# A change to a kernel

A Trainium2 kernel in raw Bass. Each change is traced through the code before it is run; then its result is given, and at the end why.

## The inputs

The reference program's inputs, by name, type and shape:

~~~text
x: float32 [3125, 128]
src: int32 [103125]
dst: int32 [103125]
edge_attr_32: float32 [103125, 32]
L0_gnn_Wq: float32 [256, 128]
L0_gnn_bq: float32 [256]
L0_gnn_Wk: float32 [256, 128]
L0_gnn_bk: float32 [256]
L0_gnn_Wv: float32 [256, 128]
L0_gnn_bv: float32 [256]
L0_gnn_We: float32 [256, 32]
L0_gnn_Wskip: float32 [128, 128]
L0_gnn_bskip: float32 [128]
L0_gnn_ln1_g: float32 [128]
L0_gnn_ln1_b: float32 [128]
L0_gnn_W1: float32 [256, 128]
L0_gnn_b1: float32 [256]
L0_gnn_W2: float32 [128, 256]
L0_gnn_b2: float32 [128]
L0_gnn_ln2_g: float32 [128]
L0_gnn_ln2_b: float32 [128]
L1_gnn_W0: float32 [128, 256]
L1_gnn_as0: float32 [4, 64]
L1_gnn_ad0: float32 [4, 64]
L1_gnn_b0: float32 [256]
L1_gnn_W1: float32 [256, 256]
L1_gnn_as1: float32 [4, 64]
L1_gnn_ad1: float32 [4, 64]
L1_gnn_b1: float32 [256]
L1_gnn_W2: float32 [256, 128]
L1_gnn_as2: float32 [4, 32]
L1_gnn_ad2: float32 [4, 32]
L1_gnn_b2: float32 [128]
L2_gnn_base_w_src: float32 [128, 128]
L2_gnn_spline_w_src: float32 [128, 128, 11]
L2_gnn_base_w_dst: float32 [128, 128]
L2_gnn_spline_w_dst: float32 [128, 128, 11]
L2_gnn_double_attn: float32 [1, 4, 32]
L2_gnn_bias: float32 [128]
L2_gnn_prelu_a: float32 []
L3_gnn_Wq: float32 [4, 128, 32]
L3_gnn_Wk: float32 [4, 128, 32]
L3_gnn_Wv: float32 [4, 128, 32]
~~~

## The kernel

This version passes the check below. Parts that the changes do not touch are left out, as marked.

~~~python
from contextlib import ExitStack
import numpy as np
import concourse.bass as bass
from concourse import mybir
F32 = mybir.dt.float32
I32 = mybir.dt.int32
BF16 = mybir.dt.bfloat16
ALU = mybir.AluOpType
ACT = mybir.ActivationFunctionType
X = mybir.AxisListType.X
P = 128
N = 3125
E = 103125
# ... lines 14 to 17 left out
G = 5
NG = NB // G
# ... lines 20 to 34 left out
QK = 4
# ... lines 36 to 39 left out
HALO = GE + 2
# ... lines 41 to 50 left out
    def sb(self, name, shape, dt=F32, stack=None):
        return (stack or self.keep).enter_context(self.nc.sbuf_tensor(name, shape, dt))
    def dram(self, name, shape, dt=F32):
        return self.nc.dram_tensor(name, shape, dt, kind="Internal").ap()
class Phase:
# ... lines 56 to 65 left out
    def sb(self, name, shape, dt=F32):
        return self.stack.enter_context(self.nc.sbuf_tensor(f"{self.name}_{name}", shape, dt))
    def ps(self, name, shape, dt=F32):
        return self.stack.enter_context(self.nc.psum_tensor(f"{self.name}_{name}", shape, dt))
    def close(self):
# ... lines 71 to 74 left out
        first = 0
        for i in range(1, len(numbers) + 1):
            if i == len(numbers) or numbers[i] != numbers[i - 1] + 1:
                self.nc.gpsimd.sem_clear(range(numbers[first], numbers[i - 1] + 1))
                first = i
# ... lines 80 to 83 left out
        self.eng, self.sem, self.steps, self.k, self.base, self.first = eng, sem, steps, 0, 0, steps is None
# ... lines 85 to 96 left out
    def link(self, ins):
        self.k += 1
        ins.then_inc(self.sem, 1)
        self.eng.wait_ge(self.sem, self.base + self.k)
# ... lines 101 to 105 left out
def reuse(eng, sem, i, per_step=1):
    if not (isinstance(i, int) and i == 0):
        eng.wait_ge(sem, i * per_step)
def behind(eng, sem, value):
    if not (isinstance(value, int) and value <= 0):
        eng.wait_ge(sem, value)
def bcast(ap, shape, axis):
    return ap.unsqueeze(axis).to_broadcast(shape)
def prepare(c, T, x_in, heads_in, dst_rows, pairs, W, table, spare):
# ... lines 115 to 126 left out
    before = ph.sb("before", [NB, 1])
# ... lines 128 to 134 left out
    S = ph.sb("S", [P, NB + 1])
# ... lines 136 to 150 left out
    gp = ph.sb("gp", [P, QK, HALO, 2], I32)
# ... lines 152 to 161 left out
    pt = ph.ps("pt", [P, 8, 512])
# ... lines 163 to 167 left out
    with nc.Block() as block:
        @block.gpsimd
        def _(g):
# ... lines 171 to 191 left out
        def _(sp):
# ... lines 193 to 201 left out
            rows = d_pen.rearrange("(k q u) e -> u q k e", k=QK, u=2)
            for u in range(2):
                sp.dma_start(rows[u], penf[:, :, u * P:u * P + P + 1]).then_inc(s("pen_out"), 16)
# ... lines 205 to 221 left out
        def _(pe):
# ... lines 223 to 225 left out
            pe.transpose(pt[:, 7, 0:NB], beginB[:], T.ident[0:NB, 0:NB]).then_inc(s("begin_ps"), 1)
            for i in range(3):
                node_in.tensor(pe, i)
            for n, (tag, of) in enumerate((("relf", relf), ("srcf", srcf), ("later", later))):
                pe.wait_ge(s(tag), 1)
                for u in range(2):
                    bank = 5 + (2 * n + u) % 3
# ... lines 233 to 245 left out
        def _(v):
# ... lines 247 to 300 left out
            v.nop(nofuse=True).then_inc(s("meta"), 1)
# ... lines 302 to 311 left out
            v.tensor_copy(srcf[:], gp[:, :, 1:GE + 1, 0]).then_inc(s("srcf"), 1)
# ... lines 313 to 353 left out
        def _(a):
# ... lines 355 to 378 left out
def message_pass(c, T, name, kind, H, C, W, F, table, nd, acc, attr=None, att=None, ring=None, own_to=None):
# ... lines 380 to 446 left out
    with nc.Block() as block:
        @block.gpsimd
        def _(gp):
            for ch in range(NCH):
                r = ch % RING
                gp.wait_ge(s("ix"), ch + 1)
                for g in range(SIZES[ch]):
                    if ch >= RING:
                        gp.wait_ge(s("scat"), BASE[ch - RING] + g + 1)
# ... lines 456 to 463 left out
        def _(sp):
            def landed(ch):
                for g in range(SIZES[ch]):
                    sp.wait_ge(s(f"got{ch % RING * GC + g}"), 32 * (ch // RING) + 32)
                sp.nop(nofuse=True).then_inc(s("chunk_in"), 1)
# ... lines 469 to 473 left out
            def attributes(ch, r, g):
                n = BASE[ch] + g
                first = sp.value_load(T.e0[0:1, bass.ds(n, 1)], min_val=0, max_val=E)
# ... lines 477 to 552 left out
        def _(v):
# ... lines 554 to 614 left out
            def messages(i, r, g):
# ... lines 616 to 619 left out
                rows = ring[:, r, 2 * g:2 * g + 2, :]
                if gatv2:
                    rows = rows.rearrange("p u (h c) -> p u h c", h=H)
# ... lines 623 to 628 left out
                v.tensor_tensor(val, val, bcast(w, [P, 2, H, C + 1], 3), ALU.mult).then_inc(s("msg"), 1)
# ... lines 630 to 637 left out
            def shrink_sums(ch):
# ... lines 639 to 645 left out
                else:
                    here = acc[:, bass.ds(block_of, 1), :].rearrange("p o (h c) -> p (o h) c", h=H)
                    v.tensor_tensor(here, here, bcast(shrink[:], [P, H, F // H], 2), ALU.mult).then_inc(s("shrunk"), 1)
                v.wait_ge(s("shrunk"), ch + 1)
            def node_maxima(ch, r, at):
# ... lines 651 to 706 left out
                if at == 7:
# ... lines 708 to 710 left out
                    if gat:
                        v.tensor_tensor(low_own[:], own[:], maxima, ALU.subtract).then_inc(s("low"), 1)
                    v.tensor_tensor(low[:], base, maxima, ALU.subtract).then_inc(s("low"), 1)
                    v.tensor_tensor(delta[:], by_head(runs[:, 0, 0:HT])[:, :, 0], by_head(maxima[0:1])[:, :, 0],
                                    ALU.subtract).then_inc(s("delta"), 1)
# ... lines 716 to 791 left out
        def _(pe):
# ... lines 793 to 829 left out
            def scatter(i, r, g):
# ... lines 831 to 841 left out
                for u in range(2):
                    rows = msgs[:, m % 2, u, :] if conv else ring[:, r, 2 * g + u, W - F:W]
                    last = pe.matmul(sc_ps[:, m % SCB, 0:F], which[:, u, :], rows, start=(u == 0), stop=(u == 1))
                last.then_inc(s("scat"), 1)
            def node_maxima(ch, r, at):
                if at == 0:
# ... lines 848 to 855 left out
                    pe.transpose(mx_ps[0:HT, V_T:V_T + P], lg[:, r if conv else 0, :], T.ident[:]).then_inc(s("v_T"), 1)
                if at == 2:
# ... lines 858 to 860 left out
                    pe.transpose(row_of(1), bwd[:, 0:1], T.ident[0:HT, 0:HT]).then_inc(s("rows_T"), 1)
# ... lines 862 to 867 left out
                if at == 6:
                    pe.wait_ge(s("whole"), ch + 1)
                    pe.nop(nofuse=True)
                    pe.transpose(mx_ps[:, WHOLE:WHOLE + HT], whole[:], T.ident[0:HT, 0:HT]).then_inc(s("whole_T"), 1)
# ... lines 872 to 876 left out
            def all_maximum(ch, at):
                if at == 0:
                    pe.wait_ge(s("by_v"), ch + 1)
                    pe.nop(nofuse=True)
                    pe.transpose(mx_ps[0:1, 0:P], top1[:], T.ident[:]).then_inc(s("v_T"), 1)
# ... lines 882 to 906 left out
        def _(a):
# ... lines 908 to 934 left out
            def widened(n):
# ... lines 936 to 939 left out
                a.copy(ohT[:, n % 2], turned[:, n // RG % RB, n % RG]).then_inc(s("ohT"), 1)
            def indices(ch, r):
                a.copy(ixb[:, r, 0:2 * SIZES[ch]], T.src[:, bass.ds(2 * BASE[ch], 2 * SIZES[ch])]).then_inc(s("ix"), 1)
            def tile_passes(ch):
                a.copy(pen[:], T.pen[0:HT, bass.ds(ch, 1), :].rearrange("p o e -> p (o e)")).then_inc(s("passes"), 1)
# ... lines 945 to 947 left out
            def weights(ch, r):
# ... lines 949 to 958 left out
                if gatv2:
                    a.activation(ring[:, r, 0:ct, :].rearrange("p t (h c) -> p t h c", h=H)[:, :, :, C],
                                 lg[:, 0, 0:H * ct].rearrange("p (t h) -> p t h", h=H), ACT.Exp,
                                 bias=T.level[:, ch, 0:1]).then_inc(s("p"), 1)
# ... lines 963 to 996 left out
class Dense:
    def __init__(self, c, T, name, acc=None, ph=None, pt=None):
        self.c, self.T, self.nc = c, T, c.nc
        self.ph = ph or Phase(c, name)
        self.s, self.sb = self.ph.sem, self.ph.sb
        self.pt = self.ph.ps("pt", [P, 8, 512]) if pt is None else pt
        self.small = self.sb("small", [P, 3, G])
        self.cen = self.sb("cen", [P, G, P])
        self.stats = self.sb("stats", [P, G, 6])
        self.mv = self.sb("mv", [P, G, 2])
# ... lines 1007 to 1011 left out
    def norm_vector(self, v, ch, i, src, out, tag, relu=False, gain=None, shift=None):
        s, small, cen, stats, mv = self.s, self.small, self.cen, self.stats, self.mv
# ... lines 1014 to 1016 left out
        v.nop(nofuse=True)
# ... lines 1018 to 1020 left out
        v.tensor_scalar(small[:, 1, :], mv[:, :, 1], LN_EPS, None, ALU.add).then_inc(s(f"{tag}_var"), 1)
# ... lines 1022 to 1028 left out
        for j in range(G):
            rstd = small[:, 2, j:j + 1]
            if gain is None:
                last = v.tensor_scalar(out[:, j, :], cen[:, j, :], rstd, 0.0, ALU.mult, ALU.max)
            else:
                last = v.scalar_tensor_tensor(out[:, j, :], cen[:, j, :], rstd, shift[:], ALU.mult, ALU.add)
# ... lines 1035 to 1040 left out
class NodeIn:
    def __init__(self, c, T, ph, pt, W, table, spare):
        self.d = Dense(c, T, "in", ph=ph, pt=pt)
        self.T, self.W, self.s, self.pt, self.table = T, W, ph.sem, pt, table
        sb = ph.sb
# ... lines 1046 to 1051 left out
    def weights(self, sp):
        for t, w in ((self.wq, "L0_Wq"), (self.bq, "L0_bq"), (self.kx, "L0_kx")):
            sp.dma_start(t[:], self.W[w]).then_inc(self.s("weights_in"), 16)
    def td_part(self, i, j):
        return self.T.nd322[:, i * G:(i + 1) * G, j * 322:(j + 1) * 322]
    def widen_vector(self, v):
        v.wait_ge(self.s("weights_in"), 48)
        v.tensor_copy(self.bq_wide, bcast(self.bq[:], [P, 2, P], 2)).then_inc(self.s("bq_wide"), 1)
    def fold_tensor(self, pe):
        s, pt = self.s, self.pt
        pe.wait_ge(s("weights_in"), 48)
# ... lines 1063 to 1069 left out
        s, pt = self.s, self.pt
# ... lines 1071 to 1073 left out
    def norm(self, v, ch, i):
        s, d = self.s, self.d
        if i > 1:
            v.wait_ge(s(f"h_out{i % 2}"), 16 * (i // 2))
            v.wait_ge(s("hT_ps"), i - 1)
        d.norm_vector(v, ch, i, d.group(self.T.xs, i), self.h[:, i % 2], "ln").then_inc(s("h"), 1)
    def td_vector(self, v, i):
# ... lines 1081 to 1084 left out
        v.tensor_tensor(self.rest[:, i % 2], self.pt[:, 0:G, 0:322], bcast(self.b[:], [P, G, 322], 1), ALU.add
                        ).then_inc(s("td"), 1)
    def gpsimd(self, gp, i):
        s = self.s
        rest = self.rest[:, i % 2]
        gp.wait_ge(s("td_first"), i + 1)
        gp.tensor_tensor(rest, rest, self.td_part(i, 0), ALU.subtract).then_inc(s("td_rest"), 1)
        gp.wait_ge(s("td_second"), i + 1)
        gp.tensor_tensor(self.td_part(i, 2), rest, self.td_part(i, 1), ALU.subtract).then_inc(s("td_third"), 1)
    def tensor(self, pe, i):
        s, pt = self.s, self.pt
# ... lines 1096 to 1100 left out
        for j in range(G):
            last = pe.transpose(pt[:, j, 0:P], self.h[:, i % 2, j, :], self.T.ident[:])
        last.then_inc(s("hT_ps"), 1)
        pe.wait_ge(s("hT"), i + 1)
        for j in range(G):
            last = pe.matmul(pt[:, j, 0:322], self.T.hs[:, i * G + j, :], self.m[:], start=True, stop=True)
# ... lines 1107 to 1112 left out
    def turned_scalar(self, a, i):
        s, pt = self.s, self.pt
        a.wait_ge(s("hT_ps"), i + 1)
        a.copy(self.T.hs[:, i * G:(i + 1) * G, :], pt[:, 0:G, 0:P]).then_inc(s("hT"), 1)
    def first_scalar(self, a, i):
        s = self.s
        a.wait_ge(s("td"), i + 1)
        a.copy(self.td_part(i, 0), self.rest[:, i % 2]).then_inc(s("td_first"), 1)
    def second_scalar(self, a, i):
        s = self.s
        a.wait_ge(s("td_rest"), i + 1)
        a.copy(self.td_part(i, 1), self.rest[:, i % 2]).then_inc(s("td_second"), 1)
def project_weights(v, s, w, HC, a_src, a_dst, prod, heads=4):
    parts = w.shape[1]
    for side, vec in enumerate((a_src, a_dst)):
        v.tensor_tensor(prod[:, side], w[:, :, 0:HC], bcast(vec[:], [P, parts, HC], 1), ALU.mult
                        ).then_inc(s("w_prod"), 1)
    v.wait_ge(s("w_prod"), 2)
    for side in range(2):
        v.tensor_reduce(w[:, :, HC + side * heads:HC + (side + 1) * heads],
                        prod[:, side].rearrange("p m (h c) -> p m h c", h=heads), X, ALU.add).then_inc(s("w_full"), 1)
def in_three(eng, sem, parts, x, rest, base=0):
    eng.tensor_copy(parts(0), x).then_inc(sem, 1)
    eng.wait_ge(sem, base + 1)
    eng.tensor_tensor(rest, x, parts(0), ALU.subtract).then_inc(sem, 1)
# ... lines 1138 to 1140 left out
    eng.tensor_tensor(rest, rest, parts(1), ALU.subtract).then_inc(sem, 1)
    eng.wait_ge(sem, base + 4)
    eng.tensor_copy(parts(2), rest).then_inc(sem, 1)
def own_logits(v, s, T, ab, own8):
    v.tensor_tensor(own8[:, :, 4:8], ab[:, :, 0:4], ab[:, :, 4:8], ALU.add).then_inc(s("own_sum"), 1)
    v.tensor_copy(own8[:, :, 0:4], ab[:, :, 4:8])
    v.wait_ge(s("own_sum"), 1)
    v.scalar_tensor_tensor(own8[:, :, 4:8], own8[:, :, 4:8], NEG_SLOPE, own8[:, :, 4:8], ALU.mult, ALU.max
                           ).then_inc(s("own_sum"), 1)
    v.wait_ge(s("own_sum"), 2)
    split = T.nd24[:].rearrange("p b (k j) -> p b k j", j=3)
    in_three(v, s("own_parts"), lambda j: split[:, :, :, j], own8[:], ab[:])
def node_after_conv(c, T, W, acc, table):
    H, C, HC = 2, 160, 256
    ph = Phase(c, "conv_out")
    s, sb = ph.sem, ph.sb
    pt = ph.ps("pt", [P, 8, 512])
    acc = acc.rearrange("p b (h c) -> p b h c", h=H)
    names = {"wv": ("L0_WvT", [P, 2 * P]), "web": ("L0_web", [67, P]), "wskip": ("L0_WskipT", [P, P]),
             "w1": ("L0_W1T", [P, 2 * P]), "b1": ("L0_b1", [P, 2]), "w2": ("L0_W2T", [P, 2, P])}
    w = {k: sb(k, shape) for k, (_, shape) in names.items()}
    w0 = sb("w0_full", [P, 1, HC + 8])
    vec_of = {"g1": "L0_ln1_g", "s1": "L0_ln1_b", "g2": "L0_ln2_g", "s2": "L0_ln2_b", "b2": "L0_b2",
              "a_src": "L1_as0", "a_dst": "L1_ad0"}
    vecs = {k: sb(k, [P, W[n].shape[-1]]) for k, n in vec_of.items()}
    passing = sb("passing", [P, P])
    den, rden = sb("den", [P, G, H]), sb("rden", [P, G, H])
    agg, att = sb("agg", [P, G, 2, P]), sb("att", [P, G, 67])
    aggT, attT = sb("aggT", [P, G, 2, P]), sb("attT", [67, G, P])
# ... lines 1170 to 1185 stand in the diff
            gp.memset(T.xs[:, NB - 1, :], 0.0).then_inc(s("x_pad"), 1)
            gp.wait_ge(s("weights_in"), 16 * n_loads)
            gp.wait_ge(s("x_in"), 32)
            for i in range(NG):
                reuse(gp, s("x1"), i)
# ... lines 1191 to 1203 stand in the diff
            sp.wait_ge(s("x_pad"), 1)
            sp.dma_start(T.xs[0:N - (NB - 1) * P, NB - 1, :], W["x"][(NB - 1) * P:N, :]).then_inc(s("x_in"), 16)
            for i in range(NG):
                sp.wait_ge(s("rows"), i + 1)
                sp.dma_start(rows_of(table, i), rows[:].rearrange("p g h c -> p g (h c)")).then_inc(s("rows_out"), 16)
            sp.wait_ge(s("rows_out"), 16 * NG)
        @block.vector
        def _(v):
            ch = Chain(v, s("dve"))
            ch.begin(0)
            def attention(i):
                mine = acc[:, blocks(i)]
                reuse(v, s("aggT_ps"), i)
                ch.link(v.tensor_scalar(den[:], mine[:, :, :, C], 1e-16, 2.0, ALU.add, ALU.mult))
                ch.link(v.reciprocal(rden[:], den[:]))
                v.tensor_tensor(agg[:], mine[:, :, :, 0:P], bcast(rden[:], [P, G, H, P], 3), ALU.mult)
                v.tensor_tensor(att[:, :, 0:66].rearrange("p g (h c) -> p g h c", h=H), mine[:, :, :, P:],
# ... lines 1221 to 1227 stand in the diff
                ch.link(last)
# ... lines 1229 to 1240 stand in the diff
                    last = v.scalar_tensor_tensor(h1[:, j, :], cen[:, j, :], std[:, 0, j:j + 1], vecs["s1"][:],
                                                  ALU.mult, ALU.add)
                last.then_inc(s("h1"), 1)
            def bend(i):
                v.wait_ge(s("up"), i + 1)
                flat = lambda t: t[:].rearrange("p m g n -> p (m g n)")
                v.scalar_tensor_tensor(flat(f1), flat(up), 0.01, flat(up), ALU.mult, ALU.max).then_inc(s("f1"), 1)
            def last_norms(i):
# ... lines 1249 to 1265 stand in the diff
                                       ).then_inc(s("shift3"), 1)
            v.memset(rows[:, :, :, 64], 1.0)
# ... lines 1268 to 1283 stand in the diff
        @block.tensor
# ... lines 1285 to 1355 stand in the diff
                a.wait_ge(s(f"var{n}"), i + 1)
                a.activation(std[:, n, :], var[:, n, :], ACT.Sqrt).then_inc(s(f"std{n}"), 1)
# ... lines 1358 to 1365 stand in the diff
                    last = a.activation(h[:, j, :], T.xs[:, i * G + j, :], ACT.Relu, bias=shift3[:, j:j + 1],
                                        scale=std[:, 2, j:j + 1])
                last.then_inc(s("h"), 1)
# ... lines 1369 to 1404 stand in the diff
    mine = own[:, i * G:(i + 1) * G, :].rearrange("p g (h c) -> p g h c", h=H)
    ch.link(v.tensor_tensor(loop_part[:], mine[:, :, :, 0:C + 1], grp[:, :, :, C + 1:C + 2].to_broadcast([P, G, H, C + 1]),
                            ALU.mult))
    ch.link(v.tensor_tensor(total[:], loop_part[:], grp[:, :, :, 0:C + 1], ALU.add))
    ch.link(v.tensor_scalar(rden[:], total[:, :, :, C], 1e-30, None, ALU.max))
    ch.link(v.reciprocal(rden[:], rden[:]))
def node_between_gats(c, T, W, name, bias_n, w_n, as_n, ad_n, HC, acc, ring, table):
    H, C = 4, 64
    CO = HC // H
    ph = Phase(c, name)
    s, sb = ph.sem, ph.sb
    pt = ph.ps("pt", [P, 8, 512])
    acc = acc.rearrange("p b (h c) -> p b h c", h=H)
    w = sb("w", [P, 2, HC + 8])
    bias = sb("bias", [P, 2])
    vec_of = {"a_src": as_n, "a_dst": ad_n}
    vecs = {k: sb(k, [P, W[n].shape[-1]]) for k, n in vec_of.items()}
    rden = sb("rden", [P, G, H])
    own = ring[:, OWN_AT:OWN_AT + NB, :]
    front, back = [ring[:, k, :].rearrange("p t w -> p (t w)") for k in (slice(0, OWN_AT), slice(OWN_AT + NB, RING * CT))]
    n_total, n_o, n_hT, n_rows = 2 * G * H * (C + 1), 2 * G * H * C, 4 * G * P, 2 * G * H * (CO + 2)
    total = front[:, 0:n_total].rearrange("p (b g h c) -> p b g h c", b=2, g=G, h=H)
    o = front[:, n_total:n_total + n_o].rearrange("p (b g f) -> p b g f", b=2, g=G)
    hT = back[:, 0:n_hT].rearrange("p (b m g n) -> p b m g n", b=2, m=2, g=G)
    rows = back[:, n_hT:n_hT + n_rows].rearrange("p (b g h c) -> p b g h c", b=2, g=G, h=H)
    ab, own8 = sb("ab", [P, NB, 8]), sb("own8", [P, NB, 8])
    prod = sb("prod", [P, 2, 2, HC])
    blocks = lambda i: slice(i * G, (i + 1) * G)
    with c.nc.Block() as block:
        @block.sync
        def _(sp):
            sp.dma_start(w[:, :, 0:HC], W[w_n]).then_inc(s("weights_in"), 16)
            for k, t in vecs.items():
                sp.dma_start(t[:], W[vec_of[k]].partition_broadcast(P)).then_inc(s("weights_in"), 16)
            sp.dma_start(bias[:], W[bias_n]).then_inc(s("bias_in"), 16)
            for i in range(NG):
                sp.wait_ge(s("rows"), i + 1)
                sp.dma_start(rows_of(table, i), rows[:, i % 2].rearrange("p g h c -> p g (h c)")
# ... lines 1443 to 1446 left out
        def _(gp):
            for i in range(NG):
                mine = own[:, blocks(i), :].rearrange("p g (h c) -> p g h c", h=H)
                behind(gp, s("o"), i - 1)
                gp.tensor_tensor(total[:, i % 2], mine[:, :, :, 0:C + 1],
                                 acc[:, blocks(i), :, C + 1:C + 2].to_broadcast([P, G, H, C + 1]), ALU.mult
                                 ).then_inc(s("loops"), 1)
        @block.vector
        def _(v):
            ch = Chain(v, s("dve"))
            ch.begin(0)
            def divided(i):
                here = total[:, i % 2]
                v.wait_ge(s("loops"), i + 1)
                ch.link(v.tensor_tensor(here, here, acc[:, blocks(i), :, 0:C + 1], ALU.add))
                ch.link(v.tensor_scalar(rden[:], here[:, :, :, C], 1e-30, None, ALU.max))
                ch.link(v.reciprocal(rden[:], rden[:]))
                behind(v, s("hT_ps"), i - 1)
                v.tensor_tensor(o[:, i % 2].rearrange("p g (h c) -> p g h c", h=H), here[:, :, :, 0:C],
                                bcast(rden[:], [P, G, H, C], 3), ALU.mult).then_inc(s("o"), 1)
            for m in range(2):
                last = v.memset(rows[:, m, :, :, CO], 1.0)
            last.then_inc(s("one"), 1)
            divided(0)
            v.wait_ge(s("weights_in"), 48)
            project_weights(v, s, w, HC, vecs["a_src"], vecs["a_dst"], prod)
            for i in range(1, NG):
                divided(i)
            v.wait_ge(s("ab"), NG)
            own_logits(v, s, T, ab, own8)
        @block.tensor
        def _(pe):
            def turn(i):
                pe.wait_ge(s("o"), i + 1)
                reuse(pe, s("hT"), i)
                for j in range(G):
                    for m in range(2):
                        to = pt[:, 5 + m, j * P:(j + 1) * P] if j < 4 else pt[:, 7, m * P:(m + 1) * P]
                        last = pe.transpose(to, o[:, i % 2, j, m * P:(m + 1) * P], T.ident[:])
                last.then_inc(s("hT_ps"), 1)
            def project(i):
                pe.wait_ge(s("hT"), i + 1)
                reuse(pe, s("rows"), i)
                for j in range(G):
                    for m in range(2):
                        last = pe.matmul(pt[:, j, 0:HC + 8], hT[:, i % 2, m, j, :], w[:, m, :], start=(m == 0), stop=(m == 1))
                last.then_inc(s("xp_ps"), 1)
            turn(0)
            pe.wait_ge(s("w_full"), 2)
# ... lines 1496 to 1500 left out
        def _(a):
            def take_turned(i):
                a.wait_ge(s("hT_ps"), i + 1)
                behind(a, s("xp_ps"), i - 1)
                for m in range(2):
                    a.activation(hT[:, i % 2, m, 0:4, :], pt[:, 5 + m, :].rearrange("p (g n) -> p g n", g=4), ACT.Relu,
                                 bias=bias[:, m:m + 1])
                    last = a.activation(hT[:, i % 2, m, 4, :], pt[:, 7, m * P:(m + 1) * P], ACT.Relu, bias=bias[:, m:m + 1])
                last.then_inc(s("hT"), 1)
            def take_rows(i):
                a.wait_ge(s("xp_ps"), i + 1)
                reuse(a, s(f"rows_out{i % 2}"), i // 2, 16)
                a.copy(ab[:, blocks(i), :], pt[:, 0:G, HC:HC + 8]).then_inc(s("ab"), 1)
                a.copy(rows[:, i % 2, :, :, CO + 1], pt[:, 0:G, HC:HC + 4])
                a.copy(rows[:, i % 2, :, :, 0:CO], pt[:, 0:G, 0:HC].rearrange("p g (h c) -> p g h c", h=H)
                       ).then_inc(s("rows"), 1)
# ... lines 1517 to 1525 left out
def linear_in_weights(v, s, w, w_att, att_of, level, att, slope):
    v.tensor_scalar(att[:], att_of[:], 1.0 - slope, None, ALU.mult)
    v.tensor_scalar(level[:], att_of[:], slope, None, ALU.mult).then_inc(s("level"), 1)
    v.wait_ge(s("level"), 1)
    for f in range(1 + BASES):
        if f:
            v.wait_ge(s("w_full"), f)
        v.tensor_tensor(w_att[:], w[:, f, :, :, 0:32], bcast(level[:].rearrange("p (h c) -> p h c", h=4), [P, 2, 4, 32], 1),
                        ALU.mult).then_inc(s("w_att"), 1)
        v.wait_ge(s("w_att"), f + 1)
        v.tensor_reduce(w[:, f, :, :, 32], w_att[:], X, ALU.add).then_inc(s("w_full"), 1)
def node_kan(c, T, W, acc, own, table, att):
    H, C = 4, 32
    HC = H * (C + 1)
    ph = Phase(c, "kan")
    s, sb = ph.sem, ph.sb
    pt = ph.ps("pt", [P, 8, 512])
# ... lines 1543 to 1546 left out
    b2 = sb("b2", [P, P])
# ... lines 1548 to 1553 left out
    stats, mv = sb("stats", [P, G, 6]), sb("mv", [P, G, 2])
    var, std, shift = sb("var", [P, G]), sb("std", [P, G]), sb("shift", [P, G])
    hT, ex = sb("hT", [P, G * P]), sb("ex", [P, G * P])
# ... lines 1557 to 1561 left out
    rows = sb("rows", [P, G, HC])
    blocks = lambda i: slice(i * G, (i + 1) * G)
    with c.nc.Block() as block:
        @block.sync
        def _(sp):
            sp.dma_start(w[:], W["L2_w"]).then_inc(s("weights_in"), 16)
            sp.dma_start(b2[:], W["L1_b2"].partition_broadcast(P)).then_inc(s("weights_in"), 16)
            sp.dma_start(att_of[:], W["L2_att"].partition_broadcast(P)).then_inc(s("weights_in"), 16)
            for i in range(NG):
                sp.wait_ge(s("both"), i + 1)
                sp.dma_start(rows_of(table, i), rows[:]).then_inc(s("both_out"), 16)
            sp.wait_ge(s("both_out"), 16 * NG)
        @block.gpsimd
        def _(gp):
            def self_loops(i):
# ... lines 1577 to 1581 left out
                gp.tensor_tensor(xb[:], T.xs[:, blocks(i), :], bcast(b2[:], [P, G, P], 1), ALU.add).then_inc(s("xb"), 1)
            gp.wait_ge(s("weights_in"), 48)
            self_loops(0)
            for n in range(NG * G):
# ... lines 1586 to 1588 left out
                gp.wait_ge(s("square1"), n + 1)
                gp.tensor_tensor(cube1[:, n % 2], cube1[:, n % 2], near1[:, n % 2], ALU.mult).then_inc(s("cube1"), 1)
        @block.vector
        def _(v):
            ch = Chain(v, s("dve"))
            ch.begin(0)
            def x_after(i):
# ... lines 1596 to 1611 left out
                v.tensor_scalar(var[:], mv[:, :, 1], LN_EPS, None, ALU.add).then_inc(s("var"), 1)
            def scales(i):
                v.wait_ge(s("std"), i + 1)
                ch.link(v.reciprocal(std[:], std[:]))
                v.scalar_tensor_tensor(shift[:], mv[:, :, 0], -1.0, std[:], ALU.mult, ALU.mult).then_inc(s("shift"), 1)
# ... lines 1617 to 1629 left out
            def splines(n):
# ... lines 1631 to 1633 left out
                v.tensor_tensor(feat[:, n % 3], cube2[:, n % 3], cube1[:, n % 2], ALU.subtract).then_inc(s("splines"), 1)
# ... lines 1635 to 1638 left out
            v.wait_ge(s("weights_in"), 48)
# ... lines 1640 to 1658 left out
        def _(pe):
            def turn(i):
# ... lines 1661 to 1664 left out
                last.then_inc(s("hT_ps"), 1)
# ... lines 1666 to 1677 left out
            pe.wait_ge(s("w_full"), 1 + BASES)
# ... lines 1679 to 1683 left out
        def _(a):
# ... lines 1685 to 1692 left out
            def deviation(i):
                a.wait_ge(s("var"), i + 1)
                a.activation(std[:], var[:], ACT.Sqrt).then_inc(s("std"), 1)
            def features(i):
                a.wait_ge(s("hT_ps"), i + 1)
                reuse(a, s("silu"), i)
                a.copy(hT[:, 0:512], pt[:, 5, :])
                a.copy(hT[:, 512:], pt[:, 6, 0:P]).then_inc(s("hT"), 1)
                a.wait_ge(s("hT"), i + 1)
                a.activation(ex[:], hT[:], ACT.Exp, scale=-1.0).then_inc(s("ex"), 1)
# ... lines 1703 to 1705 left out
            def squares(n):
# ... lines 1707 to 1709 left out
                a.nop(nofuse=True).then_inc(s("near2"), 1)
# ... lines 1711 to 1713 left out
            def results(i):
# ... lines 1715 to 1717 left out
                a.copy(rows[:], pt[:, 0:G, 0:HC]).then_inc(s("both"), 1)
# ... lines 1719 to 1734 left out
def node_after_kan(c, T, W, acc, table):
    H, C = 4, 32
    d = Dense(c, T, "kan_out", acc)
    s, pt = d.s, d.pt
    w = d.sb("w", [P, 3 * P])
    bias = d.sb("bias", [P, P])
# ... lines 1741 to 1755 left out
    hT = d.sb("hT", [P, G, P])
    rows = d.sb("rows", [P, 2, G, P + H * (C + 1)])
    val = rows[:, :, :, P:].rearrange("p b g (h c) -> p b g h c", h=H)
    with c.nc.Block() as block:
        @block.sync
        def _(sp):
            sp.dma_start(w[:], W["L3_w"]).then_inc(s("weights_in"), 16)
            sp.dma_start(bias[:], W["L2_bias"].partition_broadcast(P)).then_inc(s("weights_in"), 16)
            sp.dma_start(slope[:], W["L2_prelu_a"].partition_broadcast(P)).then_inc(s("weights_in"), 16)
            for i in range(NG):
                sp.wait_ge(s("qvk"), i + 1)
                sp.dma_start(rows_of(table, i), rows[:, i % 2]).then_inc(s(f"qvk_out{i % 2}"), 16)
# ... lines 1768 to 1770 left out
        def _(v):
# ... lines 1772 to 1786 left out
            v.wait_ge(s("weights_in"), 48)
# ... lines 1788 to 1801 left out
        def _(pe):
            pe.wait_ge(s("weights_in"), 48)
            for i in range(NG):
# ... lines 1805 to 1808 left out
                last.then_inc(s("hT_ps"), 1)
                pe.wait_ge(s("hT"), i + 1)
# ... lines 1811 to 1814 left out
        def _(a):
# ... lines 1816 to 1819 left out
            for i in range(NG):
                a.wait_ge(s("hT_ps"), i + 1)
                a.copy(hT[:], pt[:, 0:G, 3 * P:4 * P]).then_inc(s("hT"), 1)
# ... lines 1823 to 1828 left out
                a.copy(rows[:, i % 2, :, 0:P], pt[:, 0:G, 0:P]).then_inc(s("qvk"), 1)
    d.ph.close()
def node_out(c, T, acc, out):
    H, C = 4, 32
# ... lines 1833 to 1839 left out
    with c.nc.Block() as block:
        @block.vector
        def _(v):
# ... lines 1843 to 1850 left out
        def _(sp):
# ... lines 1852 to 1859 left out
def build(nc, A, out):
    c = Ctx(nc)
    T = Tables()
    T.ident = c.sb("ident", [P, P])
    T.ones = c.sb("ones", [1, P])
    T.iota = c.sb("iota", [P, P])
    T.turn = c.sb("turn", [4 * ROW, 4 * ROW])
    T.pid = c.sb("pid", [P, 1])
    T.one = c.sb("one", [P, 1])
    T.xs = c.sb("xs", [P, NB, P])
    T.hs = c.sb("hs", [P, NB, P])
    T.src = c.sb("src", [P, 2 * QN], I32)
    T.rel = c.sb("rel", [P, 2 * QN])
    T.flag = c.sb("flag", [P, 2 * QN])
    T.blk = c.sb("blk", [1, QN], I32)
    T.e0 = c.sb("e0", [1, QN], I32)
    T.chosen = c.sb("chosen", [P, NCH])
    T.first = c.sb("first", [P, NCH])
    T.level = c.sb("level", [P, NCH, 2])
    T.pen = c.sb("pen", [4 * ROW, NCH + 1, P + 1])
    T.pent = c.sb("pent", [1, NCH + 1, 2, ROW])
    T.nd24 = c.sb("nd24", [P, NB, 24], BF16)
    T.d_rel = c.dram("d_rel", [QN, GE], BF16)
    T.d_turned = c.dram("d_turned", [-(-NGR // RG), P, RG * GE], BF16)
    T.d_plain = c.dram("d_plain", [-(-NGR // RG), P, RG * GE])
# ... lines 1885 to 1888 left out
    T.nd322 = c.sb("nd322", [P, NB, 3 * 322], BF16, stack=nodes)
# ... lines 1890 to 1895 left out
    att = c.sb("att", [P, P])
    sums_of = lambda f: acc[:, 0:NB * f].rearrange("p (b f) -> p b f", f=f)
    for n, after in (("gat0", ("mid0", "L1_b0", "L1_W1", "L1_as1", "L1_ad1", 256)),
                     ("gat1", ("mid1", "L1_b1", "L1_W2", "L1_as2", "L1_ad2", 128))):
# ... lines 1900 to 1905 left out
    T.nd = c.sb("nd", [P, NB, 132])
# ... lines 1907 to 1912 left out
def arrange(inputs):
    a = {k: np.ascontiguousarray(v) for k, v in inputs.items()}
    src, dst = a["src"], a["dst"]
# ... lines 1916 to 1965 left out
~~~

## The check

Each version is built for the chip and then run in the instruction-level simulator with its race detector on. The run must end, and the outputs must be finite and agree with the reference within bounds. A version can fail by a data race, a semaphore race, a deadlock, NaN or inf, wrong values, a read of memory that it has not written, or a refusal by the build. The simulator fills memory that was never written with NaN and refuses most reads of bytes that still belong to an earlier tile.

## Change 1, to the kernel above

~~~diff
--- before.py
+++ after.py
@@ -1170,16 +1170,24 @@
     stats, mv, cen = sb("stats", [P, G, 6]), sb("mv", [P, G, 2]), sb("cen", [P, G, P])
     var, std = sb("var", [P, 3, G]), sb("std", [P, 3, G])
     shift3 = sb("shift3", [P, G])
-    h1, h1b, h1T = sb("h1", [P, G, P]), sb("h1b", [P, G, P]), sb("h1T", [P, G, P])
+    h1, h1b, h1T = sb("h1", [P, G, P]), sb("h1b", [P, 2, G, P]), sb("h1T", [P, G, P])
     up, f1 = sb("up", [P, 2, G, P]), sb("f1", [P, 2, G, P])
     pre, xs2 = sb("pre", [P, G, P]), sb("xs2", [P, G, P])
     h, hT = sb("h", [P, G, P]), sb("hT", [P, G, P])
     rows = sb("rows", [P, G, 4, 66])
     ab, own8 = sb("ab", [P, NB, 8]), sb("own8", [P, NB, 8])
     prod = sb("prod", [P, 2, 1, HC])
-    n_loads = len(w) + 1 + len(vecs)
+    first = ("wv", "web", "wskip")
+    n_loads = len(w) - len(first) + 1 + len(vecs)
     blocks = lambda i: slice(i * G, (i + 1) * G)
-    mixed = pt[:, 0:G, 0:P]
+    TURNED, HIGH, DOWN, LEFT = 0, 4, 7, 6
+    tile_of = lambda bank, n: pt[:, bank + n // 4, n % 4 * P:(n % 4 + 1) * P]
+    mixed = lambda j: tile_of(TURNED, j)
+    f2 = lambda j: tile_of(DOWN, j) if j < 4 else pt[:, LEFT, 2 * P:3 * P]
+    h1T_of = lambda j: tile_of(HIGH, j)
+    hT_of = lambda j: tile_of(TURNED + 2, j)
+    xp_of = lambda j: pt[:, TURNED + 2 + j // 2, j % 2 * HC:(j % 2 + 1) * HC] if j < 4 else pt[:, TURNED + 1, P:P + HC]
+    ab_of = lambda j: pt[:, TURNED + 1, P + HC + 8 * j:P + HC + 8 * (j + 1)]
     with c.nc.Block() as block:
         @block.gpsimd
         def _(gp):
@@ -1191,13 +1199,14 @@
                 gp.tensor_tensor(xs2[:], T.xs[:, blocks(i), :], bcast(vecs["s2"][:], [P, G, P], 1), ALU.add
                                  ).then_inc(s("xs2"), 1)
                 gp.wait_ge(s("h1"), i + 1)
-                gp.tensor_tensor(h1b[:], h1[:], bcast(vecs["b2"][:], [P, G, P], 1), ALU.add).then_inc(s("h1b"), 1)
+                behind(gp, s("pre"), i - 1)
+                gp.tensor_tensor(h1b[:, i % 2], h1[:], bcast(vecs["b2"][:], [P, G, P], 1), ALU.add).then_inc(s("h1b"), 1)
         @block.sync
         def _(sp):
-            for k, (n, _) in names.items():
-                sp.dma_start(w[k][:], W[n]).then_inc(s("weights_in"), 16)
-            for k, t in vecs.items():
-                sp.dma_start(t[:], W[vec_of[k]].partition_broadcast(P)).then_inc(s("weights_in"), 16)
+            for k in first:
+                sp.dma_start(w[k][:], W[names[k][0]]).then_inc(s("first_in"), 16)
+            for k in ("w1", "b1", "w2"):
+                sp.dma_start(w[k][:], W[names[k][0]]).then_inc(s("weights_in"), 16)
             sp.dma_start(w0[:, 0, 0:HC], W["L1_W0"]).then_inc(s("weights_in"), 16)
             sp.dma_start(T.xs[:, 0:NB - 1, :], W["x"][0:(NB - 1) * P, :].rearrange("(b p) f -> p b f", p=P)
                          ).then_inc(s("x_in"), 16)
@@ -1221,7 +1230,7 @@
                                 bcast(rden[:], [P, G, H, 33], 3), ALU.mult).then_inc(s("agg"), 1)
             def moments(src, n):
                 for j in range(G):
-                    last = v.bn_stats(out=stats[:, j, :], in_=src[:, j, :])
+                    last = v.bn_stats(out=stats[:, j, :], in_=src(j))
                 ch.link(last)
                 for j in range(G):
                     last = v.bn_aggr(out=mv[:, j, :], in_=stats[:, j, :])
@@ -1229,12 +1238,13 @@
                 v.tensor_scalar(var[:, n, :], mv[:, :, 1], LN_EPS, None, ALU.add).then_inc(s(f"var{n}"), 1)
             def scaled(src, n, i, gain):
                 for j in range(G):
-                    v.scalar_tensor_tensor(cen[:, j, :], src[:, j, :], mv[:, j, 0:1], gain[:], ALU.subtract, ALU.mult)
+                    v.scalar_tensor_tensor(cen[:, j, :], src(j), mv[:, j, 0:1], gain[:], ALU.subtract, ALU.mult)
                 v.wait_ge(s(f"std{n}"), i + 1)
                 ch.link(v.reciprocal(std[:, n, :], std[:, n, :]))
             def first_norm(i):
                 v.wait_ge(s("mixed"), i + 1)
                 reuse(v, s("h1b"), i)
+                behind(v, s("h1T_ps"), i)
                 moments(mixed, 0)
                 scaled(mixed, 0, i, vecs["g1"])
                 for j in range(G):
@@ -1249,17 +1259,20 @@
                 x = T.xs[:, blocks(i), :]
                 v.wait_ge(s("f2_ps"), i + 1)
                 v.wait_ge(s("h1b"), i + 1)
-                v.tensor_tensor(pre[:, 0:4, :], h1b[:, 0:4, :], pt[:, 5, :].rearrange("p (g n) -> p g n", g=4), ALU.add)
-                ch.link(v.tensor_tensor(pre[:, 4, :], h1b[:, 4, :], pt[:, 6, 0:P], ALU.add))
-                moments(pre, 1)
-                scaled(pre, 1, i, vecs["g2"])
+                v.tensor_tensor(pre[:, 0:4, :], h1b[:, i % 2, 0:4, :], pt[:, DOWN, :].rearrange("p (g n) -> p g n", g=4),
+                                ALU.add)
+                ch.link(v.tensor_tensor(pre[:, 4, :], h1b[:, i % 2, 4, :], f2(4), ALU.add))
+                ch_pre = lambda j: pre[:, j, :]
+                v.nop(nofuse=True).then_inc(s("pre"), 1)
+                moments(ch_pre, 1)
+                scaled(ch_pre, 1, i, vecs["g2"])
                 v.wait_ge(s("xs2"), i + 1)
                 for j in range(G):
                     last = v.scalar_tensor_tensor(x[:, j, :], cen[:, j, :], std[:, 1, j:j + 1], xs2[:, j, :],
                                                   ALU.mult, ALU.add)
                 ch.link(last)
                 v.nop(nofuse=True).then_inc(s("x1"), 1)
-                moments(x, 2)
+                moments(lambda j: x[:, j, :], 2)
                 v.wait_ge(s("std2"), i + 1)
                 ch.link(v.reciprocal(std[:, 2, :], std[:, 2, :]))
                 v.scalar_tensor_tensor(shift3[:], mv[:, :, 0], -1.0, std[:, 2, :], ALU.mult, ALU.mult
@@ -1268,16 +1281,18 @@
             v.memset(att[:, :, 66], 1.0).then_inc(s("one"), 1)
             v.wait_ge(s("one"), 1)
             attention(0)
+            v.wait_ge(s("first_in"), 16 * len(first))
+            v.tensor_tensor(passing[:], w["wskip"][:], T.ident[:], ALU.add).then_inc(s("passing"), 1)
             v.wait_ge(s("weights_in"), 16 * n_loads)
-            v.tensor_tensor(passing[:], w["wskip"][:], T.ident[:], ALU.add).then_inc(s("passing"), 1)
             project_weights(v, s, w0, HC, vecs["a_src"], vecs["a_dst"], prod)
             for k in range(NG + 1):
-                if k:
-                    last_norms(k - 1)
                 if k < NG:
                     first_norm(k)
                     if k + 1 < NG:
                         attention(k + 1)
+                if k:
+                    last_norms(k - 1)
+                if k < NG:
                     bend(k)
             v.wait_ge(s("ab"), NG)
             own_logits(v, s, T, ab, own8)
@@ -1285,71 +1300,76 @@
         def _(pe):
             def turn_sums(i):
                 pe.wait_ge(s("agg"), i + 1)
-                reuse(pe, s("up"), i)
-                behind(pe, s("rows"), i - 1)
+                reuse(pe, s("h1"), i)
+                behind(pe, s("rows"), i - 2)
                 for j in range(G):
                     for m in range(2):
-                        pe.transpose(pt[:, j, m * P:(m + 1) * P], agg[:, j, m, :], T.ident[:])
-                    last = pe.transpose(pt[0:67, j, 2 * P:3 * P], att[:, j, :], T.ident[:])
+                        pe.transpose(tile_of(TURNED, 2 * j + m), agg[:, j, m, :], T.ident[:])
+                    last = pe.transpose(tile_of(TURNED, 2 * G + j)[0:67, :], att[:, j, :], T.ident[:])
                 last.then_inc(s("aggT_ps"), 1)
             def mix(i):
                 pe.wait_ge(s("aggT"), i + 1)
                 for j in range(G):
                     for m in range(2):
-                        pe.matmul(pt[:, j, 0:P], aggT[:, j, m, :], w["wv"][:, m * P:(m + 1) * P], start=(m == 0), stop=False)
-                    pe.matmul(pt[:, j, 0:P], attT[:, j, :], w["web"][:], start=False, stop=False)
-                    last = pe.matmul(pt[:, j, 0:P], T.hs[:, i * G + j, :], passing[:], start=False, stop=True)
+                        pe.matmul(mixed(j), aggT[:, j, m, :], w["wv"][:, m * P:(m + 1) * P], start=(m == 0), stop=False)
+                    pe.matmul(mixed(j), attT[:, j, :], w["web"][:], start=False, stop=False)
+                    last = pe.matmul(mixed(j), T.hs[:, i * G + j, :], passing[:], start=False, stop=True)
                 last.then_inc(s("mixed"), 1)
             def turn_h1(i):
                 pe.wait_ge(s("h1"), i + 1)
+                reuse(pe, s("up"), i)
                 for j in range(G):
-                    last = pe.transpose(pt[:, j // 4, j % 4 * P:(j % 4 + 1) * P], h1[:, j, :], T.ident[:])
+                    last = pe.transpose(h1T_of(j), h1[:, j, :], T.ident[:])
                 last.then_inc(s("h1T_ps"), 1)
             def way_up(i):
                 pe.wait_ge(s("h1T"), i + 1)
                 flat = h1T[:].rearrange("p g n -> p (g n)")
                 for m in range(2):
-                    pe.matmul(pt[:, m, :], w["w1"][:, m * P:(m + 1) * P], flat[:, 0:512], start=True, stop=True)
-                    last = pe.matmul(pt[:, 2, m * P:(m + 1) * P], w["w1"][:, m * P:(m + 1) * P], flat[:, 512:], start=True,
-                                     stop=True)
+                    pe.matmul(pt[:, HIGH + m, :], w["w1"][:, m * P:(m + 1) * P], flat[:, 0:512], start=True, stop=True)
+                    last = pe.matmul(pt[:, LEFT, m * P:(m + 1) * P], w["w1"][:, m * P:(m + 1) * P], flat[:, 512:],
+                                     start=True, stop=True)
                 last.then_inc(s("up_ps"), 1)
             def way_down(i):
                 pe.wait_ge(s("f1"), i + 1)
-                behind(pe, s("rows"), i)
+                reuse(pe, s("pre"), i)
                 for j in range(G):
                     for m in range(2):
-                        last = pe.matmul(pt[:, 5 + j // 4, j % 4 * P:(j % 4 + 1) * P], f1[:, m, j, :], w["w2"][:, m, :],
-                                         start=(m == 0), stop=(m == 1))
+                        last = pe.matmul(f2(j), f1[:, m, j, :], w["w2"][:, m, :], start=(m == 0), stop=(m == 1))
                 last.then_inc(s("f2_ps"), 1)
             def turn_h(i):
                 pe.wait_ge(s("h"), i + 1)
-                for j in range(4):
-                    pe.transpose(pt[:, 7, j * P:(j + 1) * P], h[:, j, :], T.ident[:])
-                pe.transpose(pt[:, 6, P:2 * P], h[:, 4, :], T.ident[:]).then_inc(s("hT_ps"), 1)
+                if i + 1 < NG:
+                    pe.wait_ge(s("aggT"), i + 2)
+                for j in range(G):
+                    last = pe.transpose(hT_of(j), h[:, j, :], T.ident[:])
+                last.then_inc(s("hT_ps"), 1)
             def project(i):
                 pe.wait_ge(s("hT"), i + 1)
                 for j in range(G):
-                    last = pe.matmul(pt[:, 3 + j, 0:HC + 8], hT[:, j, :], w0[:, 0, :], start=True, stop=True)
+                    pe.matmul(xp_of(j), hT[:, j, :], w0[:, 0, 0:HC], start=True, stop=True)
+                    last = pe.matmul(ab_of(j), hT[:, j, :], w0[:, 0, HC:], start=True, stop=True)
                 last.then_inc(s("xp_ps"), 1)
-            pe.wait_ge(s("weights_in"), 16 * n_loads)
+            turn_sums(0)
+            pe.wait_ge(s("first_in"), 16 * len(first))
+            pe.wait_ge(s("passing"), 1)
+            mix(0)
             for k in range(NG + 1):
                 if k < NG:
-                    turn_sums(k)
-                if k == 0:
-                    pe.wait_ge(s("passing"), 1)
-                    pe.wait_ge(s("w_full"), 2)
-                if k:
-                    way_down(k - 1)
-                if k < NG:
-                    mix(k)
+                    turn_h1(k)
+                    if k + 1 < NG:
+                        turn_sums(k + 1)
+                    if k == 0:
+                        pe.wait_ge(s("weights_in"), 16 * n_loads)
+                        pe.wait_ge(s("w_full"), 2)
+                    way_up(k)
+                    if k + 1 < NG:
+                        mix(k + 1)
                 if k:
                     turn_h(k - 1)
                 if k < NG:
-                    turn_h1(k)
+                    way_down(k)
                 if k:
                     project(k - 1)
-                if k < NG:
-                    way_up(k)
         @block.scalar
         def _(a):
             def deviation(i, n):
@@ -1358,8 +1378,9 @@
             def take_sums(i):
                 a.wait_ge(s("aggT_ps"), i + 1)
                 reuse(a, s("mixed"), i)
-                a.copy(aggT[:], pt[:, 0:G, 0:2 * P].rearrange("p g (m n) -> p g m n", m=2))
-                a.copy(attT[:], pt[0:67, 0:G, 2 * P:3 * P]).then_inc(s("aggT"), 1)
+                flat = pt[:, TURNED:TURNED + 4, :].rearrange("p b n -> p (b n)")
+                a.copy(aggT[:].rearrange("p g m n -> p (g m n)"), flat[:, 0:2 * G * P])
+                a.copy(attT[:].rearrange("p g n -> p (g n)"), flat[0:67, 2 * G * P:3 * G * P]).then_inc(s("aggT"), 1)
             def next_h(i):
                 a.wait_ge(s("shift3"), i + 1)
                 for j in range(G):
@@ -1369,36 +1390,53 @@
             def take_up(i):
                 a.wait_ge(s("up_ps"), i + 1)
                 for m in range(2):
-                    a.activation(up[:, m, 0:4, :], pt[:, m, :].rearrange("p (g n) -> p g n", g=4), ACT.Identity,
+                    a.activation(up[:, m, 0:4, :], pt[:, HIGH + m, :].rearrange("p (g n) -> p g n", g=4), ACT.Identity,
                                  bias=w["b1"][:, m:m + 1])
-                    last = a.activation(up[:, m, 4, :], pt[:, 2, m * P:(m + 1) * P], ACT.Identity, bias=w["b1"][:, m:m + 1])
+                    last = a.activation(up[:, m, 4, :], pt[:, LEFT, m * P:(m + 1) * P], ACT.Identity,
+                                        bias=w["b1"][:, m:m + 1])
                 last.then_inc(s("up"), 1)
+            def take_h1(i):
+                a.wait_ge(s("h1T_ps"), i + 1)
+                a.copy(h1T[:, 0:4, :], pt[:, HIGH, :].rearrange("p (g n) -> p g n", g=4))
+                a.copy(h1T[:, 4, :], h1T_of(4)).then_inc(s("h1T"), 1)
+            def take_h(i):
+                a.wait_ge(s("hT_ps"), i + 1)
+                a.copy(hT[:, 0:4, :], pt[:, TURNED + 2, :].rearrange("p (g n) -> p g n", g=4))
+                a.copy(hT[:, 4, :], hT_of(4)).then_inc(s("hT"), 1)
             def take_rows(i):
                 a.wait_ge(s("xp_ps"), i + 1)
                 reuse(a, s("rows_out"), i, 16)
-                a.copy(ab[:, blocks(i), :], pt[:, 3:8, HC:HC + 8]).then_inc(s("ab"), 1)
-                a.copy(rows[:, :, :, 65], pt[:, 3:8, HC:HC + 4])
-                a.copy(rows[:, :, :, 0:64], pt[:, 3:8, 0:HC].rearrange("p g (h c) -> p g h c", h=4)).then_inc(s("rows"), 1)
+                wide = pt[:, TURNED + 1, P + HC:P + HC + 8 * G].rearrange("p (g e) -> p g e", e=8)
+                a.copy(ab[:, blocks(i), :], wide).then_inc(s("ab"), 1)
+                a.copy(rows[:, :, :, 65], wide[:, :, 0:4])
+                for half in range(2):
+                    a.copy(rows[:, 2 * half:2 * half + 2, :, 0:64],
+                           pt[:, TURNED + 2 + half, :].rearrange("p (g h c) -> p g h c", g=2, h=4))
+                a.copy(rows[:, 4, :, 0:64], xp_of(4).rearrange("p (h c) -> p h c", h=4)).then_inc(s("rows"), 1)
+            for k, t in vecs.items():
+                a.dma_start(t[:], W[vec_of[k]].partition_broadcast(P)).then_inc(s("weights_in"), 16)
             a.wait_ge(s("one"), 1)
+            take_sums(0)
+            deviation(0, 0)
             for k in range(NG + 1):
                 if k < NG:
-                    take_sums(k)
+                    take_h1(k)
+                    if k + 1 < NG:
+                        take_sums(k + 1)
                 if k:
                     deviation(k - 1, 1)
+                if k < NG:
+                    if k == 0:
+                        a.wait_ge(s("weights_in"), 16 * n_loads)
+                    take_up(k)
+                if k:
                     deviation(k - 1, 2)
                     next_h(k - 1)
-                    a.wait_ge(s("hT_ps"), k)
-                    a.copy(hT[:, 0:4, :], pt[:, 7, :].rearrange("p (g n) -> p g n", g=4))
-                    a.copy(hT[:, 4, :], pt[:, 6, P:2 * P]).then_inc(s("hT"), 1)
-                if k < NG:
-                    deviation(k, 0)
-                    a.wait_ge(s("h1T_ps"), k + 1)
-                    a.copy(h1T[:, 0:4, :], pt[:, 0, :].rearrange("p (g n) -> p g n", g=4))
-                    a.copy(h1T[:, 4, :], pt[:, 1, 0:P]).then_inc(s("h1T"), 1)
+                    take_h(k - 1)
+                if k + 1 < NG:
+                    deviation(k + 1, 0)
                 if k:
                     take_rows(k - 1)
-                if k < NG:
-                    take_up(k)
     ph.close()
 def with_self_loop(v, ch, i, acc, own, loop_part, total, rden, H, C):
     grp = acc[:, i * G:(i + 1) * G]
~~~

### Trace

**Step 1. Hunks in order.**
- Allocation: `h1b` becomes `[P, 2, G, P]`. `first` and the PSUM maps `tile_of`, `f2`, `h1T_of`, `hT_of`, `xp_of`, `ab_of` are new; `n_loads` and `mixed` are redefined.
- gpsimd: `h1b[:, i % 2]`, plus `behind(gp, s("pre"), i - 1)`.
- sync: three loads move to `first_in`. The vector loads move to the scalar queue.
- vector: `src(j)` is called, `h1T_ps` is waited for, `pre` is new, f2 is read from banks 7 and 6, and `first_norm(k)` now precedes `last_norms(k - 1)`.
- tensor: new banks, new waits and a new order.
- scalar: `take_h1` and `take_h`, new banks, a new order, and seven DMA starts.

**Step 2. Load counts.** `names` has six entries, so `n_loads` = 6 - 3 + 1 + 7 = 11. The increments of `weights_in` come from w1, b1, w2, w0 and seven vectors, also 11, all waited for at the full 176. `first_in` gets 3 × 16 = 48, as waited. `passing` needs only wskip, covered by 48. The scalar queue issues its DMAs before its first wait, so no cycle arises. `b1` is read after ACT's `weights_in` wait. This closes.

**Step 3. PSUM map.** With G = 5:
- turned sums: tiles 0 to 14, banks 0 to 3
- `mixed`: bank 0, and bank 1 columns 0:128
- `hT_of`: bank 2, and bank 3 columns 0:128
- `xp_of`: banks 2 and 3, and bank 1 columns 128:384
- `ab_of`: bank 1 columns 384:424
- `h1T_of`: bank 4, and bank 5 columns 0:128
- way up: banks 4 and 5, and bank 6 columns 0:256
- `f2`: bank 7, and bank 6 columns 256:384

No matmul output crosses a bank. Banks 1 and 6 are each shared by different stages at different columns.

**Step 4. Byte reuse on banks 0 to 3.** Does `turn_sums(k+1)` overwrite unread data? It waits for `h1` >= k+1, so mixed(k) is consumed, and for `rows` >= k-1, so rows k-2, the last projected, are out. `turn_h(k-1)` overwrites turned sums of k+1. Its own wait `aggT` >= k+1 is one short for those, but `mix(k+1)` earlier on PE waited for k+2. `project(k-1)` waits for `hT` >= k. Bytes are ordered.

**Step 5. Accumulation bits.** Could a `start=True` in bank 1 or 6 break an open group? Each mixed tile finishes its four matmuls before the next starts. `project` starts after `mix(k+1)` is issued in full, and each f2 tile is started and stopped in two adjacent matmuls. Matmuls complete in program order, as the Trainium skill states on its TensorE page. Cleared bits do not alter data, so the values are safe.

**Step 6. SBUF buffers.** `h1b` slot i % 2 is rewritten after `pre` >= i-1, which means step i-2 has read it. `pre` is raised by a nop after `ch.link`, which waited for completion. `h1` is rewritten after `h1b` >= i and `h1T_ps` >= i. For `f1`, `last_norms(k-1)` has waited `f2_ps` >= k before `bend(k)`. For `shift3` and `std[:, 2]`, `f2_ps` >= k implies `turn_h(k-2)` ran, hence `h` of k-2 was complete. `up` of k follows `h1` of k, which follows `bend(k-1)` on the in-order vector queue. `aggT` waits for `mixed`. `h`, `hT` and `h1T` are covered by ACT's previous takes. All close.

**Step 7. Deadlock, trips 0, 2 and 5.** At k = 0, DVE issues attention(0), which lets PE turn and ACT copy. `passing` frees mix(0), then first_norm(0) gets std0 from ACT's prologue. At k = 2, DVE runs first_norm(2), whose std0 comes from ACT iteration 1, then attention(3). `last_norms(1)` needs `f2_ps` >= 2 from PE iteration 1, std1 before `take_up(2)`, and std2 after it. `take_up(2)` needs `way_up(2)`, which needs agg(3), already issued. gpsimd needs `x1` >= 2 for xs2(2), raised by last_norms(1). At k = 5 only the tails run, with `rows` reaching 5. No cycle appears.

**Step 8. Bank 6 across engines.** Is `way_up(k)` ordered behind the vector read of f2(4)? PE writes `pt[:, LEFT, m * P:(m + 1) * P]` after `h1T` >= k+1. DVE reads `pre[:, 4, :]`'s input `f2(4)` in `last_norms(k-1)`, after `first_norm(k)` and `attention(k+1)`. The only wait on that read is `reuse(pe, s("pre"), i)`, and it stands in `way_down`, later on PE. Before `way_up(1)`, PE has waited for h1 >= 2, up >= 1, agg >= 3, and h1T >= 2. Each can be met before `last_norms(0)` reads bank 6. The columns differ (0:256 against 256:384), but bank and quadrants are the same, and nothing orders the two.

**Step 9. Bank 1 across engines.** After `bend(k)`, DVE goes straight to `first_norm(k+1)`, which reads `mixed(4)` in bank 1 in both `moments` and `scaled`. PE, released by the same `f1`, runs `way_down(k)` and then `project(k-1)`, which writes `ab_of(j)` and `xp_of(4)` in bank 1. `project` waits only for `hT` >= k, with no wait on `h1` of k+1. ACT's `take_rows(k-1)` then reads bank 1 too, without a wait on DVE. At k = 1, `project(0)` and `first_norm(2)` run side by side. The PE work before the first bank 1 write is ten small matmuls and one xp matmul, while DVE's norm holds a dozen instructions and a round trip to ACT, so overlap in time is likely as well.

The Trainium skill on PSUM says two engines on the same bank and quadrant collide even at disjoint columns, reads against reads included, and asks for guarding by bank. In the old code, first_norm's banks 0 to 4 were kept from `project` by `turn_h1`'s wait on `h1`, issued earlier on PE. That separation is gone.

**Step 10. Legality and space.** `h1b` grows by 2560 bytes per partition, and the total cannot be formed. The new copies of PSUM are fp32 reads by ACT over whole banks or contiguous spans. `w0[:, 0, HC:]` has 8 columns, matching `ab_of`. Its bytes are written by `project_weights`, awaited through `w_full` >= 2. Nothing is refused on the printed lines.

**Step 11. Weighing.** Bytes, counts and progress all close. What remains is bank sharing: bank 6 between `way_up(1)` and `last_norms(0)`, met first in program order, and bank 1 between `project`, `take_rows` and `first_norm`, which lacks order on every trip from k = 1 to 3. The check names a PSUM bank conflict as a data race, so that is the expected failure. The remaining doubt is whether the detector judges by bank or by bytes, since by bytes alone the version is clean.

Verdict before the run: it fails with a data race (chance of passing: 33 in 100).

### Result

The version failed with a data race.

~~~text
PsumBankConflict: PSUM bank conflict (core 0): PE WRITE(conv_out_pt) and the earlier DVE READ(conv_out_pt) both use PSUM bank 6, partitions 0-31, and nothing orders them: the earlier instruction is DVE instruction #3723 and engine PE is only synchronized with DVE instructions through #3721.
Prior Instruction I-54194 : DVE TensorTensor out=[dt.float32@conv_out_pre_set+512:[[640, 128], [1, 128]]] in=[dt.float32@conv_out_h1b_set+512:[[1280, 128], [1, 128]], dt.float32@conv_out_pt_set+3328:[[4096, 128], [1, 128]]] op=AluOpType.add  update:S[conv_out_dve]++1
Current Instruction I-54704 :  PE Matmult out=[dt.float32@conv_out_pt_set+3072:[[4096, 128], [1, 128]]] in=[dt.float32@conv_out_h1T_set+512:[[640, 128], [1, 128]], dt.float32@conv_out_w1_set:[[256, 128], [1, 128]]] start_tensor_calc=True stop_tensor_calc=True tile_size=(128, 128) tile_position=(0, 0) 
~~~

## Trying a fix

Step 8: bank 6 holds `way_up`'s PE write at offset 3072 and DVE's `f2(4)` read at 3328, instruction #3723; PE knows DVE only through #3721. The `pre` wait belongs before `way_up`. Step 9 names the same slip in bank 1, so `project` needs a wait too.

~~~diff
--- before.py
+++ after.py
@@ -1324,4 +1324,5 @@
             def way_up(i):
                 pe.wait_ge(s("h1T"), i + 1)
+                reuse(pe, s("pre"), i)
                 flat = h1T[:].rearrange("p g n -> p (g n)")
                 for m in range(2):
@@ -1332,5 +1333,4 @@
             def way_down(i):
                 pe.wait_ge(s("f1"), i + 1)
-                reuse(pe, s("pre"), i)
                 for j in range(G):
                     for m in range(2):
@@ -1346,4 +1346,6 @@
             def project(i):
                 pe.wait_ge(s("hT"), i + 1)
+                if i + 2 < NG:
+                    pe.wait_ge(s("h1"), i + 3)
                 for j in range(G):
                     pe.matmul(xp_of(j), hT[:, j, :], w0[:, 0, 0:HC], start=True, stop=True)
~~~

`pre` >= k needs only `way_down(k-1)`, already issued, so `way_up(k)` can proceed. `project(k-1)` waits for `h1` >= k+2; `mix(k+1)` and `turn_h(k-1)` precede it, and ACT runs `deviation(k+1, 0)` before `take_rows(k-1)`, so no cycle forms. That also orders ACT's bank 1 reads behind `first_norm(k+1)`. The last two projections need no extra wait. No space or semaphore is added; a hidden fault on left-out lines is the main doubt. Chance of passing: 87 in 100.

The patched version passed the check.

The patched version passed, but it was not run on a chip. The patch cures both unordered pairs. The bank 1 hunk was not tested alone. "`pre` >= k needs only `way_down(k-1)`" is false: the add also waits for `h1b` and follows `first_norm(k)` and `attention(k+1)` on DVE. Given up: overlap of `way_up(k)`, even its bank 4 and 5 matmuls, with the bank 6 read, and of `project(k-1)` with `first_norm(k+1)`.

## Why change 1 failed

The deciding rule comes from the Trainium skill's PSUM page and the message: order engines by bank and quadrant, disjoint columns included. By that page a chip is harmed whenever the two accesses overlap in time, with an error and mostly wrong data read.

The kernel before the change put `way_up` in banks 0 to 2 and f2 in banks 5 and 6, so this pair shared no bank.

The trace in hindsight. The forecast was right, and step 8 decided it with the exact pair.

Step 8, false: "The only wait on that read is `reuse(pe, s("pre"), i)`". `turn_h(k-1)` waits on `h`, which follows `shift3` and so the read. It too stands after `way_up(k)`, so the finding holds.

Step 9, false: "without a wait on DVE". `deviation(k + 1, 0)` waits on `var0` before `take_rows(k - 1)`, so only the `scaled` reads stay unordered with ACT. Also false: "a dozen instructions". `first_norm` issues 11 + 6 + 5 = 22. "overlap in time is likely" was a guess.

Step 10, false: "over whole banks or contiguous spans". `wide[:, :, 0:4]` takes four of every eight columns. It is still a legal read, so nothing follows from it.

Step 11, false: "The check names a PSUM bank conflict as a data race". The check lists a data race and does not mention PSUM banks; only the result shows that a bank conflict counts as one.

The result settles step 11's doubt: the detector judges by bank. Step 9's bank 1 fault between `project` and `first_norm` rests on the code alone. No run reported it, and the patched version orders that pair through `h1`.

To carry over. When stages on two engines access one PSUM bank in the same quadrant, whatever the columns, check for each pair of accesses that a wait stands before the later one and orders it behind the earlier one. A wait that comes only later in the loop does not help.
